# A change to a kernel

A Trainium2 kernel in raw Bass. Each change is traced through the code before it is run; then its result is given, and at the end why.

## The inputs

From the reference program:

~~~python
kernel_name = 'mk_adaln_d1_jaxref_r4_c55e5d'
_drawn_inputs = setup_inputs
def setup_inputs(seed: int=0):
    np.random.seed(seed)
    _w = jnp.asarray
    def _L0_attn_setup():
        import jax, jax.numpy as jnp
        import numpy as np
        B, T = (4, 512)
        D_MODEL = 256
        N_HEADS = 8
        HEAD_DIM = 64
        KV_LRANK = 64
        def _orthogonalize_per_head(w):
            chunks = w.reshape(N_HEADS, HEAD_DIM, D_MODEL)
            def ns(m):
                A = m @ m.T
                Bm = 1.5 * jnp.eye(HEAD_DIM, dtype=m.dtype) - 0.5 * A
                return Bm @ m
            return jax.vmap(ns)(chunks).reshape(w.shape)
        key = jax.random.key(seed)
        ks = jax.random.split(key, 6)
        def lin(k, out_dim, in_dim):
            bound = 1.0 / np.sqrt(in_dim)
            return jax.random.uniform(k, (out_dim, in_dim), jnp.float32, -bound, bound)
        Wq = _orthogonalize_per_head(lin(ks[0], N_HEADS * HEAD_DIM, D_MODEL))
        return {'x': jax.random.normal(ks[1], (B, T, D_MODEL), jnp.float32), 'Wq': Wq, 'Wkv_down': lin(ks[2], KV_LRANK, D_MODEL), 'Wk_up': lin(ks[3], N_HEADS * HEAD_DIM, KV_LRANK), 'Wv_up': lin(ks[4], N_HEADS * HEAD_DIM, KV_LRANK), 'Wo': lin(ks[5], D_MODEL, N_HEADS * HEAD_DIM)}
    _L0_attn_in = _L0_attn_setup()
    def _L0_ffn_setup():
        import jax, jax.numpy as jnp
        import numpy as np
        R = 64
        key = jax.random.key(seed)
        k1, k2, k3 = jax.random.split(key, 3)
        B, S, D_IN, D_OUT = (8, 1024, 256, 256)
        x = jax.random.normal(k1, (B, S, D_IN), dtype=jnp.float32)
        weight = jax.random.normal(k2, (D_OUT, D_IN), dtype=jnp.float32) * (1.0 / np.sqrt(D_IN))
        disha = jax.random.normal(k3, (R, D_OUT), dtype=jnp.float32) * 0.01
        return {'x': x, 'weight': weight, 'disha': disha}
    _L0_ffn_in = _L0_ffn_setup()
    _L0_c = _w((lambda *s: np.random.randn(*s).astype(np.float32) * 0.05)(16, 256))
    _L0_wmod = _w((lambda *s: np.random.randn(*s).astype(np.float32) * 0.05)(256, 6 * 256) * 256 ** (-0.5))
    _d = {'L0_attn_x': _L0_attn_in['x'], 'L0_attn_Wq': _L0_attn_in['Wq'], 'L0_attn_Wkv_down': _L0_attn_in['Wkv_down'], 'L0_attn_Wk_up': _L0_attn_in['Wk_up'], 'L0_attn_Wv_up': _L0_attn_in['Wv_up'], 'L0_attn_Wo': _L0_attn_in['Wo'], 'L0_ffn_weight': _L0_ffn_in['weight'], 'L0_ffn_disha': _L0_ffn_in['disha'], 'L0_c': _L0_c, 'L0_wmod': _L0_wmod}
    _x0 = _d['L0_attn_x']
    _d['L0_attn_x'] = jax.random.normal(jax.random.fold_in(jax.random.key(seed), 1), (16, 1024, 256), dtype=_x0.dtype)
    del _x0
    return _d
def setup_inputs(seed=0):
    import zlib
    import numpy as np
    out = dict(_drawn_inputs(seed))
    spreads = {}
    factors = {'L0_attn_Wq': 8.0,
     'L0_attn_Wkv_down': 8.0,
     'L0_attn_Wk_up': 8.0,
     'L0_attn_Wv_up': 8.0,
     'L0_attn_Wo': 8.0,
     'L0_ffn_weight': 5.997,
     'L0_ffn_disha': 37.496}
    for name, (base, spread) in spreads.items():
        noise = np.random.default_rng([zlib.crc32(name.encode()), seed]).standard_normal(out[name].shape)
        drawn = base * np.exp(spread * noise) if base else spread * noise
        out[name] = jnp.asarray(drawn.astype(out[name].dtype))
    for name, factor in factors.items():
        out[name] = (out[name] * factor).astype(out[name].dtype)
    return out
~~~

## The kernel

This version passes the check below. Parts that the changes do not touch are left out, as marked.

~~~python
from contextlib import ExitStack
from functools import lru_cache
import concourse.bass as bass
from concourse import mybir
P = 128
ALU = mybir.AluOpType
ACT = mybir.ActivationFunctionType
AX_X = mybir.AxisListType.X
F32 = mybir.dt.float32
F32R = mybir.dt.float32r
B, T, D = 16, 1024, 256
H, HD, R = 8, 64, 64
PAIRS = H // 2
HALF = T // 2
NT = T // P
NF = D // P
STEPS = H * NT
SCALE = float(HD) ** -0.5
EPS = 1e-5
GATE_FLOOR = 0.25
CHUNKS = 4
CT = NT // CHUNKS
RING = 4
ADDS = NT - 1
QUARTERS = 4
QR, QC = P // QUARTERS, T // QUARTERS
GROUPS = STEPS // NT
SPREAD_LAG, RECIP_LAG, OUT_LAG, BACK_LAG, MIX_LAG = 1, 2, 2, 3, 5
MIXED = 2
MAX_LAG = 48
AHEAD_LOAD, AHEAD_STATS, AHEAD_APPLY = 44, (48, 49, 50, 51), 53
NEXT_LOAD, NEXT_STATS, NEXT_APPLY = 61, (0, 1, 2, 3), 4
HALVES = (tuple(range(NT // 2, NT)), tuple(range(NT // 2)))
OUT_GATES_LOAD, OUT_GATE, OUT_HI, OUT_LO = 44, 52, 54, (56, 59)
FFN_GATE, FFN_HI, FFN_LO = (1, 8), (3, 9), (3, 11)
PLAN = {
    "query": (40, 42, 50, 58, STEPS, STEPS + 2, STEPS + 4, STEPS + 6),
    "norm_t": (8, 10, 16, 18),
    "latent": (26, 32),
    "values_t": (54, 60),
    "mixed_hi": (9, 16, 24, 40),
    "mixed_lo": (10, 17, 25, 41),
    "out_proj": (12, 14, 20, 22, 30, 36, 44, 46),
    "norm2": (16, 25, 38, 49),
    "norm2_t": (24, 34, 48, 56),
    "h2_split": (25, 35, 49, 57),
    "ffn": (28, 38, 52, 62),
}
def step_of(kind, i):
    if kind in PLAN:
        return PLAN[kind][i]
    return {
        "max_row": STEPS - NT + 1 + NT * i,
        "denominator": NT * (i + 1) + 3,
    }[kind]
LAST = {
    "mixed_hi": (1, 2, 5, 6),
    "mixed_lo": (1, 2, 5, 6),
    "out_proj": (2, 3, 4, 4, 8, 8, 10, 10),
    "norm2": (4, 5, 9, 11),
    "norm2_t": (7, 9, 12, 13),
    "h2_split": (7, 9, 12, 13),
    "ffn": (9, 11, 14, 15),
}
FIRST = {
    "norm_t": (1, 2, 3, 4),
    "latent": (6, 8),
    "query": (10, 12, 50, 58) + PLAN["query"][4:],
    "wo_t": (49, 51),
    "gate": (52,),
    "wo_fold": (53, 55, 56, 59),
    "values_t": (54, 60),
    "weight_t": (61, 62),
}
FOLDS = {"wo_t": (2, 1), "gate": (1, 1), "wo_fold": (4, 1), "weight_t": (2, 1)}
PIECES = {"norm_t": (2 * NF, 1), "latent": (2, 1), "values_t": (2, 1), "query": (2 * PAIRS, 1), "max_row": (GROUPS, 1),
          "denominator": (GROUPS, 0), "out_proj": (NT, -1), "norm2_t": (CHUNKS, -1), "ffn": (CHUNKS, -1)}
class Slot:
    def __init__(self, c, par, has_nn=True, has_n=True, has_c=True, has_o=True):
        self.c, self.n, self.o = c, c + 1, c - 1
        self.par = par
        self.has_nn, self.has_n, self.has_c, self.has_o = has_nn, has_n, has_c, has_o
        self.pieces = self._pieces()
    def _batch(self, which):
        return {1: (self.n, self.has_n), 0: (self.c, self.has_c), -1: (self.o, self.has_o)}[which]
    def step(self, kind, i):
        if kind in LAST and not self.has_c:
            return LAST[kind][i]
        if kind in FIRST and self.c < 0:
            return FIRST[kind][i]
        return step_of(kind, i)
    def _pieces(self):
        found = []
        for rank, (kind, (count, which)) in enumerate([*PIECES.items(), *(FOLDS.items() if self.c < 0 else ())]):
            for i in range(count):
                s = self.step(kind, i)
                w = which
                if s >= STEPS:
                    s, w = s - STEPS, which - 1
                batch, there = self._batch(w)
                if there:
                    found.append((s, rank, kind, i, w))
        return sorted(found)
    def at(self, s):
        return [(kind, i, self._batch(w)[0], w) for (t, _, kind, i, w) in self.pieces if t == s]
    def rooms(self):
        return FIRST_ROOMS if self.c < 0 else (0,) if self.has_c else LAST_ROOMS
    def place(self, kind, i):
        at = [(k, j) for (_, _, k, j, _) in self.pieces].index((kind, i))
        rooms = self.rooms()
        room = rooms[at % len(rooms)]
        return room, self.used(room) + at // len(rooms)
    def used(self, room):
        count = 0
        for c in range(-1, self.c):
            z = flagged(c)
            if room in z.rooms():
                count += len(range(z.rooms().index(room), len(z.pieces), len(z.rooms())))
        return count
    def max_item(self, s):
        if s >= MAX_LAG:
            return (self.n, s - MAX_LAG) if self.has_n else None
        return (self.c, STEPS - MAX_LAG + s) if self.has_c else None
@lru_cache(None)
def flagged(c):
    return Slot(c, c % 2, has_nn=c + 2 < B, has_n=c + 1 < B, has_c=0 <= c < B, has_o=c > 0)
FIRST_ROOMS = (0, 1, 2, 3)
LAST_ROOMS = (0, 4, 5, 6, 7, 2, 3)
ROOMS = 8
def first(z):
    return z.n == 0
def run_slots(eng, body):
    for c in range(-1, B + 1):
        body(flagged(c))
def need(eng, sem, count):
    if count > 0:
        eng.wait_ge(sem, count)
def need_alone(eng, sem, count):
    need(eng, sem, count)
    eng.nop(nofuse=True)
def adaln_block(nc, x, wq, wkv_down, wk_up, wv_up, wo, weight, disha, c, wmod, out):
    gates_dram = nc.dram_tensor("gates_scratch", [B, 2 * D], F32, kind="Internal").ap()
    recip_dram = nc.dram_tensor("recip_scratch", [2, T], F32, kind="Internal").ap()
    with ExitStack() as ctx:
        def sb(name, shape, dt=F32):
            return ctx.enter_context(nc.sbuf_tensor(name, shape, dt))
        def psum(name, shape):
            return ctx.enter_context(nc.psum_tensor(name, shape, F32))
        def sem(name):
            return ctx.enter_context(nc.semaphore(name))
        ps_scores = psum("ps_score", [P, T])
        ps_max = [psum(f"ps_max{i}", [P, T]) for i in range(2)]
        ps_mix = psum("ps_mix", [P, HALF])
        ps_side = psum("ps_side", [P, HALF])
        ps_score = [ps_scores[:, i * HALF:(i + 1) * HALF] for i in range(2)]
# ... lines 156 to 182 left out
        query = sb("query", [P, H, T], F32R)
        query_m = sb("query_m", [P, 2, T], F32R)
        neg_max = sb("neg_max", [P, STEPS])
        max_row = [sb(f"max_row{i}", [NT, P], F32R) for i in range(2)]
        probs = sb("probs", [P, RING, T])
        prob_sum = [sb(f"prob_sum{i}", [P, T]) for i in range(2)]
        recip = sb("recip", [P, HALF])
        denoms = sb("denoms", [P, HALF // R])
        denoms_r = sb("denoms_r", [P, HALF // R])
        prob_total = recip
        mixed = [sb(f"mixed{i}", [P, PAIRS, T]) for i in range(2)]
        mixed_hi = sb("mixed_hi", [P, PAIRS, CT * P], F32R)
        mixed_lo = sb("mixed_lo", [P, PAIRS, CT * P], F32R)
        x_mid = [sb(f"x_mid{i}", [P, CT, D]) for i in range(CHUNKS)]
        stats2 = [sb(f"stats2_{i}", [P, CT, 6]) for i in range(2)]
        moments2 = [sb(f"moments2_{i}", [P, CT, 2]) for i in range(2)]
        rstd2 = [sb(f"rstd2_{i}", [P, 3, CT]) for i in range(2)]
        x_norm2 = sb("x_norm2", [P, CT, D])
        gates = sb("gates", [P, 2, D])
        h2_t = sb("h2_t", [P, NF, CT * P])
        h2_hi = sb("h2_hi", [P, NF, CT * P], F32R)
        h2_lo = sb("h2_lo", [P, NF, CT * P], F32R)
        w_ffn_gated = x_norm2[:, :, :]
        stage = [m[:, :, :].rearrange("p a t -> p (a t)") for m in mixed]
        s_wmod = stage[0][:, 0:3072].rearrange("p (k n) -> p k n", k=NF)
        s_wo = stage[0][:, 3072:4096].rearrange("p (k n) -> p k n", k=NF)
        s_wq = stage[1][:, 0:1024].rearrange("p (k n) -> p k n", k=PAIRS)
# ... lines 210 to 222 left out
        def full(eng, z, kind, i, wait=need):
            room, count = z.place(kind, i)
            wait(eng, side_full[room], count + 1)
        def drained(eng, z, kind, i, wait=need):
            room, count = z.place(kind, i)
            wait(eng, side_drained[room], count + 1)
        def last_full(eng, z):
            for room in flagged(z.c - 1).rooms():
                need(eng, side_full[room], z.used(room))
        def last_drained(eng, z):
            for room in flagged(z.c - 1).rooms():
                need(eng, side_drained[room], z.used(room))
        def mixed_parts(z, i):
            if not z.has_c and i % 2:
                return [query_m[:, j, :].rearrange("p (k n) -> p k n", k=PAIRS) for j in range(2)]
            return mixed_hi[:, :, :], mixed_lo[:, :, :]
        def h2_parts(z, g):
            if not z.has_c and g % 2:
                return [t[:, :, 0:CT * P] for t in (h_whole, h_hi, h_lo)]
            return h2_t[:, :, :], h2_hi[:, :, :], h2_lo[:, :, :]
        def group_queries(g):
            p, half = divmod(g, 2)
            return query[:, 2 * p:2 * p + 2, half * HALF:(half + 1) * HALF]
        def normed2(z, g):
            if not z.has_c and g % 2:
                return values[0][:, :, :].rearrange("p k n -> p (k n)").rearrange("p (j d) -> p j d", j=CT)
            return x_norm2[:, :, :]
# ... lines 250 to 263 left out
        x_mid_loaded = [sem(f"x_mid_loaded{i}") for i in range(CHUNKS)]
# ... lines 265 to 274 left out
        side_drained = [sem(f"side_drained{r}") for r in range(ROOMS)]
# ... lines 276 to 282 left out
        mixed_split = sem("mixed_split")
        w_ffn_hi_done = sem("w_ffn_hi_done")
        w_ffn_split = sem("w_ffn_split")
        h2_hi_done = sem("h2_hi_done")
        h2_split = sem("h2_split")
        query_hi_done = sem("query_hi_done")
        key_hi_done = sem("key_hi_done")
        adds_done = sem("adds_done")
# ... lines 291 to 304 left out
        stats2_steps = sem("stats2_steps")
        rstd2_steps = sem("rstd2_steps")
        x_normed2 = sem("x_normed2")
# ... lines 308 to 395 left out
        def _(pe):
# ... lines 397 to 419 left out
            def project(side, rows, cols):
                products = [(w, h, f) for f in range(NF) for w, h in ((w_in_hi, h_hi), (w_in_hi, h_lo), (w_in_lo, h_hi))]
                for j, (w, h, f) in enumerate(products):
                    last = nc.tensor.matmul(side[:, :], w[:, f, rows], h[:, f, cols],
                                            start=(j == 0), stop=(j == len(products) - 1))
                return last
            def mix(z, s):
# ... lines 427 to 431 left out
                        need(pe, side_drained[1], z.used(1))
                for j in range(2):
                    last = nc.tensor.matmul(ps_mix[j * R:j * R + R, :], values[par][:, k, :],
                                     probs[:, s % RING, j * HALF:(j + 1) * HALF],
                                     start=(k == 0), stop=(k == NT - 1))
                if k == NT - 1:
                    last.then_inc(group_done, 1)
            def scores(z, s):
                g, k = divmod(s, NT)
# ... lines 441 to 477 left out
            def side_work(z, s):
                for kind, i, b, w in z.at(s):
# ... lines 480 to 521 left out
                    elif kind == "out_proj":
                        if i == 0:
                            need(pe, w_out_split, len(OUT_LO) * (b + 1))
                        g, j = divmod(i, CT)
                        need(pe, mixed_split, CHUNKS * b + g + 1)
                        need(pe, side_drained[room], count)
                        m_hi, m_lo = mixed_parts(z, g)
                        products = [(mp, wp, p) for p in range(PAIRS)
                                    for mp, wp in ((m_hi, w_out_hi), (m_lo, w_out_hi), (m_hi, w_out_lo))]
                        for q, (mp, wp, p) in enumerate(products):
                            last = nc.tensor.matmul(side[:, 0:D], mp[:, p, j * P:(j + 1) * P],
                                                    wp[:, p, :], start=(q == 0), stop=(q == len(products) - 1))
                    elif kind == "norm2_t":
                        need(pe, x_normed2, NT * b + CT * (i + 1))
                        need(pe, side_drained[room], count)
# ... lines 537 to 592 left out
            def slot(z):
                for s in range(STEPS):
                    scores(z, s)
                    maximum(z, s)
                    mixes(z, s)
                    side_work(z, s)
            run_slots(pe, slot)
        @block.scalar
        def _(act):
            act.wait_ge(c_loaded, 32)
            nc.scalar.activation(s_silu[:, 0, :, :], s_c, ACT.Exp, scale=-1.0).then_inc(exp_c_made, 1)
            def split_h2(z, g):
                drained(act, z, "norm2_t", g)
                old = g - 1 if z.has_c else g - 2
                if old >= 0:
                    full(act, z, "ffn", old)
                else:
                    last_full(act, z)
                whole, hi, lo = h2_parts(z, g)
                nc.scalar.activation(hi, whole, ACT.Copy).then_inc(h2_hi_done, 1)
            act.wait_ge(fold_a_kept, 6)
            nc.scalar.activation(w_in_hi[:, :, :], s_w_in, ACT.Copy).then_inc(w_hi_done, 1)
            def slot(z):
                for s in range(STEPS):
                    if z.has_c:
                        old = s - RING
                        go, ko = divmod(old, NT)
                        need(act, adds_done, ADDS * (GROUPS * z.c + go) + max(ko, 1))
                        for half in range(2):
                            need(act, scores_ready, 2 * (STEPS * z.c + s) + half + 1)
                            nc.scalar.activation(probs[:, s % RING, half * HALF:(half + 1) * HALF], ps_score[half],
                                                 ACT.Exp, scale=SCALE).then_inc(exps_done, 1)
                    if s % NT == 2 and (z.has_o if s < NT else z.has_c):
                        g, zg = (s // NT - 1, z) if s >= NT else (GROUPS - 1, flagged(z.o))
                        p, half = divmod(g, 2)
                        need(act, group_done, GROUPS * zg.c + g + 1)
                        nc.scalar.activation(mixed[zg.par][:, p, half * HALF:(half + 1) * HALF], ps_mix[:, :],
                                             ACT.Copy).then_inc(group_evacuated, 1)
                    if s == FFN_HI[z.has_c] and z.has_o:
                        need(act, ffn_gated, z.o + 1)
                        nc.scalar.activation(w_ffn_hi[:, :, :], w_ffn_gated, ACT.Copy).then_inc(w_ffn_hi_done, 1)
                    if s == OUT_HI and z.has_c:
                        need(act, out_gated, z.c + 1)
                        nc.scalar.activation(w_out_hi[:, :, :], w_out_gated[:, :, :], ACT.Copy).then_inc(w_out_hi_done, 1)
                    for g in range(CHUNKS):
                        if z.has_o and z.has_c and s == z.step("h2_split", g):
                            split_h2(z, g)
                    for g in range(CHUNKS):
                        if z.has_o and s == z.step("mixed_hi", g):
# ... lines 642 to 644 left out
                                need(act, group_mixed, GROUPS * (z.o + 1))
                            old = g - 1 if z.has_c else g - 2
                            if old >= 0:
                                for j in range(CT):
                                    full(act, z, "out_proj", CT * old + j)
                            else:
                                last_full(act, z)
                            nc.scalar.activation(mixed_parts(z, g)[0], mixed[1 - z.par][:, :, g * CT * P:(g + 1) * CT * P],
                                                 ACT.Copy).then_inc(mixed_hi_done, 1)
                    for kind, i, b, w in z.at(s):
                        room, count = z.place(kind, i)
                        side = rooms[room]
                        if kind == "query":
# ... lines 658 to 716 left out
        def _(pool):
# ... lines 718 to 724 left out
            def inverse_root(moments, rstd, steps, count):
                nc.gpsimd.tensor_scalar(rstd[:, 0, :], moments[:, :, 1], EPS, None, ALU.add).then_inc(steps, 1)
                nc.gpsimd.tensor_scalar(rstd[:, 2, :], moments[:, :, 0], -1.0, None, ALU.mult).then_inc(steps, 1)
                need(pool, steps, count + 2)
                n = rstd.shape[2]
                nc.gpsimd.tensor_tensor(out=rstd[:, 1, :], in0=rstd[:, 0, :], in1=minus_half[:, 0:n], op=ALU.pow).then_inc(steps, 1)
                need_alone(pool, steps, count + 3)
            def apply(n, part):
                tiles = HALVES[part]
                cols = slice(tiles[0], tiles[-1] + 1)
                need_alone(pool, stats1_steps, 2 * NT * n + NT * (part + 1))
                inverse_root(moments1[:, cols, :], rstd1[:, :, cols], rstd1_steps, 3 * (2 * n + part))
                for t in tiles:
                    nc.gpsimd.tensor_scalar(x_in[:, t, :], x_in[:, t, :], rstd1[:, 2, t:t + 1], rstd1[:, 1, t:t + 1],
                                            ALU.add, ALU.mult).then_inc(x_normed, 1)
# ... lines 740 to 754 left out
            def add_probs(z, s):
                g, k = divmod(s, NT)
                if k == 0:
                    return
                done = ADDS * (GROUPS * z.c + g) + k - 1
                total = prob_sum[g % 2]
                need(pool, exps_done, 2 * (STEPS * z.c + s + 1))
                if k > 1:
                    need(pool, adds_done, done)
                before = probs[:, (s - 1) % RING, :] if k == 1 else total[:, :]
                nc.gpsimd.tensor_tensor(out=total[:, :], in0=before, in1=probs[:, s % RING, :], op=ALU.add).then_inc(adds_done, 1)
            def slot(z):
                for s in range(STEPS):
                    if s == 0 and z.has_o:
                        add_probs(Slot(z.o, 1 - z.par), STEPS - 1)
                    if s > 0 and z.has_c:
                        add_probs(z, s - 1)
                    if s == NEXT_APPLY:
                        if z.has_o:
                            last_drained(pool, z)
                            nc.gpsimd.tensor_copy(mod2[:, :], mod_cols[:, z.o:z.o + 1, 4:8].rearrange("p b k -> p (b k)")).then_inc(mod2_set, 1)
                    if s == NEXT_APPLY and z.has_n:
                        if first(z):
                            apply(0, 0)
                        apply(z.n, 1)
                        last_drained(pool, z)
                        if first(z):
                            pool.wait_ge(mod_kept, 4)
                        nc.gpsimd.tensor_copy(mod1[:, :], mod_cols[:, z.n:z.n + 1, 0:4].rearrange("p b k -> p (b k)")).then_inc(mod1_set, 1)
                    if s == STEPS - 1 and first(z):
                        make_gates(z)
                    if s == (STEPS - 1 if first(z) else AHEAD_APPLY) and z.has_nn:
                        apply(z.n + 1, 0)
                    if s == FFN_GATE[z.has_c] and z.has_o:
                        need(pool, gates_loaded, 16 * (z.o + 1))
                        last_full(pool, z)
                        if z.o == 0:
                            for k in range(NF):
                                drained(pool, flagged(-1), "weight_t", k)
                        nc.gpsimd.tensor_tensor(out=w_ffn_gated[:, :, :], in0=w_ffn[:, :, :],
                                                in1=gates[:, 1:2, :].broadcast_to([P, NF, D]), op=ALU.mult).then_inc(ffn_gated, 1)
                    if s == OUT_GATE and z.has_c:
                        need(pool, gates_loaded, 16 * (z.c + 1))
                        if z.has_o:
                            full(pool, z, "out_proj", NT - 1)
                        else:
                            for i in range(4):
                                drained(pool, flagged(-1), "wo_fold", i)
                        nc.gpsimd.tensor_tensor(out=w_out_gated[:, :, :], in0=w_out[:, :, :],
                                                in1=gates[:, 0:1, :].broadcast_to([P, PAIRS, D]), op=ALU.mult).then_inc(out_gated, 1)
                    for g in range(CHUNKS):
                        if z.has_o and s == z.step("norm2", g):
                            old = g - 1 if z.has_c else g - 2
                            if old >= 0:
                                full(pool, z, "norm2_t", old, need_alone)
                            need_alone(pool, stats2_steps, 2 * (NT * z.o + CT * (g + 1)))
                            inverse_root(moments2[g % 2], rstd2[g % 2], rstd2_steps, 3 * (CHUNKS * z.o + g))
                            for j in range(CT):
                                nc.gpsimd.tensor_scalar(normed2(z, g)[:, j, :], x_mid[g][:, j, :], rstd2[g % 2][:, 2, j:j + 1],
                                                        rstd2[g % 2][:, 1, j:j + 1], ALU.add, ALU.mult).then_inc(x_normed2, 1)
            run_slots(pool, slot)
        @block.vector
        def _(dve):
            def statistics(n, part, i):
                t = HALVES[part][i]
                if i == 0:
                    need(dve, x_loaded[part], 16 * (n + 1))
                nc.vector.bn_stats(stats1[:, t, :], x_in[:, t, :]).then_inc(stats1_steps, 1)
                need_alone(dve, stats1_steps, 2 * (NT * n + NT // 2 * part + i) + 1)
                nc.vector.bn_aggr(moments1[:, t, :], stats1[:, t, :]).then_inc(stats1_steps, 1)
# ... lines 825 to 849 left out
            def divide(z, s):
                for kind, i, b, w in z.at(s - RECIP_LAG):
                    if kind == "denominator" and z.has_c:
                        need(dve, denoms_spread, 16 * QUARTERS * (GROUPS * b + i + 1))
                        need(dve, recips_out, 16 * (GROUPS * b + i))
                        nc.vector.reciprocal(denoms_r[:, :], denoms[:, :]).then_inc(recips_done, 1)
                zb = z if s >= MIX_LAG else flagged(z.c - 1)
                for kind, i, b, w in zb.at((s - MIX_LAG) % STEPS):
                    if kind == "denominator" and zb.has_c:
                        need(dve, recips_back, 32 * (GROUPS * b + i + 1))
                        need(dve, group_evacuated, GROUPS * b + i + 1)
                        mpar = zb.par if w == 0 else 1 - zb.par
                        p, half = divmod(i, 2)
                        raw = mixed[mpar][:, p, half * HALF:(half + 1) * HALF]
                        nc.vector.tensor_tensor(raw, raw, recip[:, :], ALU.mult).then_inc(group_mixed, 1)
            def divide_last(z, s):
                for kind, i, b, w in z.at(s):
                    if kind == "denominator" and not z.has_c:
                        room, count = z.place(kind, i)
                        need(dve, side_full[room], count + 1)
                        for q in range(CT):
                            cols = slice(q * QC, (q + 1) * QC)
                            done = recips_done if q < CT - 1 else side_drained[room]
                            nc.vector.reciprocal(recip[:, cols], rooms[room][:, cols]).then_inc(done, 1)
                        need(dve, group_evacuated, GROUPS * (b + 1))
                        for q in range(CT):
                            raw = mixed[1 - z.par][:, PAIRS - 1, HALF + q * QC:HALF + (q + 1) * QC]
                            if q < CT - 1:
                                need_alone(dve, recips_done, GROUPS * b + i + 1 + q)
                            else:
                                need_alone(dve, side_drained[room], count + 1)
                            nc.vector.tensor_tensor(raw, raw, recip[:, q * QC:(q + 1) * QC], ALU.mult).then_inc(group_mixed, 1)
            dve.wait_ge(w_hi_done, 1)
            nc.vector.tensor_tensor(w_in_lo[:, :, :], s_w_in, w_in_hi[:, :, :].bitcast(F32), ALU.subtract).then_inc(w_split, 1)
            def slot(z):
                for s in range(STEPS):
# ... lines 886 to 892 left out
                    if s == FFN_LO[z.has_c] and z.has_o:
                        need(dve, w_ffn_hi_done, z.o + 1)
                        nc.vector.tensor_tensor(w_ffn_lo[:, :, :], w_ffn_gated, w_ffn_hi[:, :, :].bitcast(F32),
                                                ALU.subtract).then_inc(w_ffn_split, 1)
                    if s in OUT_LO and z.has_c:
                        need(dve, w_out_hi_done, z.c + 1)
# ... lines 899 to 901 left out
                    for g in range(CHUNKS):
                        if z.has_o and s == z.step("mixed_lo", g):
                            need(dve, mixed_hi_done, CHUNKS * z.o + g + 1)
                            hi, lo = mixed_parts(z, g)
                            nc.vector.tensor_tensor(lo, mixed[1 - z.par][:, :, g * CT * P:(g + 1) * CT * P],
                                                    hi.bitcast(F32), ALU.subtract).then_inc(mixed_split, 1)
                    for kind, i, b, w in z.at(s - 1):
                        if kind == "norm_t":
# ... lines 910 to 912 left out
                            cols = slice(half * HALF, (half + 1) * HALF)
                            nc.vector.tensor_tensor(h_lo[:, f, cols], h_whole[:, i % 2, :], h_hi[:, f, cols].bitcast(F32),
                                                    ALU.subtract).then_inc(h_split, 1)
                    if z.has_n and not first(z) and s in NEXT_STATS:
                        statistics(z.n, 1, NEXT_STATS.index(s))
                    for i, t in enumerate(AHEAD_STATS):
                        if z.has_nn and s == (STEPS - 1 if first(z) else t):
                            statistics(z.n + 1, 0, i)
                    for g in range(CHUNKS):
                        if z.has_o and s == z.step("h2_split", g):
                            need(dve, h2_hi_done, CHUNKS * z.o + g + 1)
                            whole, hi, lo = h2_parts(z, g)
                            nc.vector.tensor_tensor(lo, whole, hi.bitcast(F32), ALU.subtract).then_inc(h2_split, 1)
                    for kind, i, b, w in z.at(s):
                        room, count = z.place(kind, i)
# ... lines 928 to 936 left out
                        elif kind == "latent":
                            need(dve, key_hi_done, 4 * b + 2 * (i + 1))
                            cols = slice(i * HALF, (i + 1) * HALF)
                            nc.vector.tensor_tensor(key_lo[1 - z.par][:, cols], side,
                                                    key_hi[1 - z.par][:, cols].bitcast(F32), ALU.subtract).then_inc(side_drained[room], 1)
                        elif kind == "weight_t":
                            need(dve, side_full[room], count + 1)
                            nc.vector.tensor_tensor(w_ffn[:, i, :], side[:, 0:D], s_disha, ALU.add).then_inc(side_drained[room], 1)
                        elif kind == "out_proj":
                            g, j = divmod(i, CT)
                            need(dve, side_full[room], count + 1)
                            need(dve, x_mid_loaded[g], 16 * (b + 1))
                            nc.vector.tensor_tensor(x_mid[g][:, j, :], side[:, 0:D], x_mid[g][:, j, :], ALU.add).then_inc(side_drained[room], 1)
                            need(dve, side_drained[room], count + 1)
                            if g >= 2:
                                need(dve, rstd2_steps, 3 * (CHUNKS * b + g - 1))
                            nc.vector.bn_stats(stats2[g % 2][:, j, :], x_mid[g][:, j, :]).then_inc(stats2_steps, 1)
                            need_alone(dve, stats2_steps, 2 * (NT * b + i) + 1)
                            nc.vector.bn_aggr(moments2[g % 2][:, j, :], stats2[g % 2][:, j, :]).then_inc(stats2_steps, 1)
                        elif kind == "ffn":
                            need(dve, side_full[room], count + 1)
                            nc.vector.tensor_tensor(x_mid[i][:, :, :], side.rearrange("p (j d) -> p j d", j=CT),
                                                    x_mid[i][:, :, :], ALU.add).then_inc(side_drained[room], 1)
            run_slots(dve, slot)
_INS = ['L0_attn_x', 'L0_attn_Wq', 'L0_attn_Wkv_down', 'L0_attn_Wk_up', 'L0_attn_Wv_up', 'L0_attn_Wo',
        'L0_ffn_weight', 'L0_ffn_disha', 'L0_c', 'L0_wmod']
_OUTS = [((B, T, D), 'float32')]
def kernel(**inputs):
# ... lines 965 to 970 left out
    for name in _INS:
        a = _np.ascontiguousarray(inputs[name])
        arrays[f"in_{name}_dram"] = a
        args.append(nc.dram_tensor(f"in_{name}_dram", a.shape, _mybir.dt.from_np(a.dtype), kind="ExternalInput").ap())
    for i, (shape, dtype) in enumerate(_OUTS):
        dt = _mybir.dt.from_np(_np.dtype(dtype))
        args.append(nc.dram_tensor(f"out_{i}_dram", shape, dt, kind="ExternalOutput").ap())
# ... lines 978 to 982 left out
~~~

## The check

Each version is built for the chip and then run in the instruction-level simulator with its race detector on. The run must end, and the outputs must be finite and agree with the reference within bounds. A version can fail by a data race, a semaphore race, a deadlock, NaN or inf, wrong values, a read of memory that it has not written, or a refusal by the build. The simulator fills memory that was never written with NaN and refuses most reads of bytes that still belong to an earlier tile.

## Change 1, to the kernel above

~~~diff
--- before.py
+++ after.py
@@ -20,43 +20,43 @@
 GATE_FLOOR = 0.25
 CHUNKS = 4
 CT = NT // CHUNKS
-RING = 4
+RING = 6
 ADDS = NT - 1
 QUARTERS = 4
 QR, QC = P // QUARTERS, T // QUARTERS
 GROUPS = STEPS // NT
-SPREAD_LAG, RECIP_LAG, OUT_LAG, BACK_LAG, MIX_LAG = 1, 2, 2, 3, 5
-MIXED = 2
+SPREAD_LAG, RECIP_LAG, OUT_LAG, BACK_LAG, MIX_LAG = 1, 2, 2, 3, 4
+MIXED = 4
 MAX_LAG = 48
-AHEAD_LOAD, AHEAD_STATS, AHEAD_APPLY = 44, (48, 49, 50, 51), 53
-NEXT_LOAD, NEXT_STATS, NEXT_APPLY = 61, (0, 1, 2, 3), 4
+AHEAD_LOAD, AHEAD_STATS, AHEAD_APPLY = 22, (29, 33, 37, 41), 43
+NEXT_LOAD, NEXT_STATS, NEXT_APPLY = 47, (1, 1, 1, 1), 2
 HALVES = (tuple(range(NT // 2, NT)), tuple(range(NT // 2)))
-OUT_GATES_LOAD, OUT_GATE, OUT_HI, OUT_LO = 44, 52, 54, (56, 59)
-FFN_GATE, FFN_HI, FFN_LO = (1, 8), (3, 9), (3, 11)
+OUT_GATES_LOAD, OUT_GATE, OUT_HI, OUT_LO = 8, 27, 45, (45, 49)
+FFN_GATE, FFN_HI, FFN_LO = (1, 3), (3, 5), (3, 5)
 PLAN = {
-    "query": (40, 42, 50, 58, STEPS, STEPS + 2, STEPS + 4, STEPS + 6),
-    "norm_t": (8, 10, 16, 18),
-    "latent": (26, 32),
-    "values_t": (54, 60),
-    "mixed_hi": (9, 16, 24, 40),
-    "mixed_lo": (10, 17, 25, 41),
-    "out_proj": (12, 14, 20, 22, 30, 36, 44, 46),
-    "norm2": (16, 25, 38, 49),
-    "norm2_t": (24, 34, 48, 56),
-    "h2_split": (25, 35, 49, 57),
-    "ffn": (28, 38, 52, 62),
+    "query": (32, 36, 40, 44, 48, 52, STEPS, STEPS + 4),
+    "norm_t": (8, 12, 16, 20),
+    "latent": (24, 28),
+    "values_t": (42, 46),
+    "mixed_hi": (6, 11, 15, 23),
+    "mixed_lo": (9, 13, 17, 25),
+    "out_proj": (10, 14, 22, 30),
+    "norm2": (11, 19, 35, 51),
+    "norm2_t": (18, 34, 50, 56),
+    "h2_split": (21, 37, 53, 57),
+    "ffn": (26, 38, 54, 62),
 }
 def step_of(kind, i):
     if kind in PLAN:
         return PLAN[kind][i]
     return {
-        "max_row": STEPS - NT + 1 + NT * i,
-        "denominator": NT * (i + 1) + 3,
+        "max_row": STEPS - NT + 5 + NT * i,
+        "denominator": NT * (i + 1) + 1,
     }[kind]
 LAST = {
     "mixed_hi": (1, 2, 5, 6),
     "mixed_lo": (1, 2, 5, 6),
-    "out_proj": (2, 3, 4, 4, 8, 8, 10, 10),
+    "out_proj": (2, 4, 8, 10),
     "norm2": (4, 5, 9, 11),
     "norm2_t": (7, 9, 12, 13),
     "h2_split": (7, 9, 12, 13),
@@ -65,7 +65,7 @@
 FIRST = {
     "norm_t": (1, 2, 3, 4),
     "latent": (6, 8),
-    "query": (10, 12, 50, 58) + PLAN["query"][4:],
+    "query": (10, 12, 50, 52, 57, 58) + PLAN["query"][6:],
     "wo_t": (49, 51),
     "gate": (52,),
     "wo_fold": (53, 55, 56, 59),
@@ -74,7 +74,7 @@
 }
 FOLDS = {"wo_t": (2, 1), "gate": (1, 1), "wo_fold": (4, 1), "weight_t": (2, 1)}
 PIECES = {"norm_t": (2 * NF, 1), "latent": (2, 1), "values_t": (2, 1), "query": (2 * PAIRS, 1), "max_row": (GROUPS, 1),
-          "denominator": (GROUPS, 0), "out_proj": (NT, -1), "norm2_t": (CHUNKS, -1), "ffn": (CHUNKS, -1)}
+          "denominator": (GROUPS, 0), "out_proj": (CHUNKS, -1), "norm2_t": (CHUNKS, -1), "ffn": (CHUNKS, -1)}
 class Slot:
     def __init__(self, c, par, has_nn=True, has_n=True, has_c=True, has_o=True):
         self.c, self.n, self.o = c, c + 1, c - 1
@@ -190,7 +190,7 @@
         denoms = sb("denoms", [P, HALF // R])
         denoms_r = sb("denoms_r", [P, HALF // R])
         prob_total = recip
-        mixed = [sb(f"mixed{i}", [P, PAIRS, T]) for i in range(2)]
+        mixed = sb("mixed", [P, 2 * PAIRS + 3, HALF])
         mixed_hi = sb("mixed_hi", [P, PAIRS, CT * P], F32R)
         mixed_lo = sb("mixed_lo", [P, PAIRS, CT * P], F32R)
         x_mid = [sb(f"x_mid{i}", [P, CT, D]) for i in range(CHUNKS)]
@@ -203,7 +203,7 @@
         h2_hi = sb("h2_hi", [P, NF, CT * P], F32R)
         h2_lo = sb("h2_lo", [P, NF, CT * P], F32R)
         w_ffn_gated = x_norm2[:, :, :]
-        stage = [m[:, :, :].rearrange("p a t -> p (a t)") for m in mixed]
+        stage = [probs[:, 2:, :].rearrange("p a t -> p (a t)"), mixed[:, :, :].rearrange("p a t -> p (a t)")]
         s_wmod = stage[0][:, 0:3072].rearrange("p (k n) -> p k n", k=NF)
         s_wo = stage[0][:, 3072:4096].rearrange("p (k n) -> p k n", k=NF)
         s_wq = stage[1][:, 0:1024].rearrange("p (k n) -> p k n", k=PAIRS)
@@ -240,6 +240,13 @@
             if not z.has_c and g % 2:
                 return [t[:, :, 0:CT * P] for t in (h_whole, h_hi, h_lo)]
             return h2_t[:, :, :], h2_hi[:, :, :], h2_lo[:, :, :]
+        def mixed_block(par, p, half):
+            base, count = (0, PAIRS + 1) if half == 0 else (PAIRS + 1, PAIRS + 2)
+            return mixed[:, base + (count - 1 - p if par else p), :]
+        def mixed_chunk(par, g):
+            base, count = (0, PAIRS + 1) if g < CHUNKS // 2 else (PAIRS + 1, PAIRS + 2)
+            at = base + (count - PAIRS if par else 0)
+            return mixed[:, at:at + PAIRS, (g % 2) * CT * P:(g % 2 + 1) * CT * P]
         def group_queries(g):
             p, half = divmod(g, 2)
             return query[:, 2 * p:2 * p + 2, half * HALF:(half + 1) * HALF]
@@ -432,7 +439,7 @@
                         need(pe, side_drained[1], z.used(1))
                 for j in range(2):
                     last = nc.tensor.matmul(ps_mix[j * R:j * R + R, :], values[par][:, k, :],
-                                     probs[:, s % RING, j * HALF:(j + 1) * HALF],
+                                     probs[:, (STEPS * z.c + s) % RING, j * HALF:(j + 1) * HALF],
                                      start=(k == 0), stop=(k == NT - 1))
                 if k == NT - 1:
                     last.then_inc(group_done, 1)
@@ -522,15 +529,16 @@
                     elif kind == "out_proj":
                         if i == 0:
                             need(pe, w_out_split, len(OUT_LO) * (b + 1))
-                        g, j = divmod(i, CT)
-                        need(pe, mixed_split, CHUNKS * b + g + 1)
-                        need(pe, side_drained[room], count)
-                        m_hi, m_lo = mixed_parts(z, g)
+                        need(pe, mixed_split, CHUNKS * b + i + 1)
+                        need(pe, side_drained[room], count)
+                        m_hi, m_lo = mixed_parts(z, i)
                         products = [(mp, wp, p) for p in range(PAIRS)
                                     for mp, wp in ((m_hi, w_out_hi), (m_lo, w_out_hi), (m_hi, w_out_lo))]
-                        for q, (mp, wp, p) in enumerate(products):
-                            last = nc.tensor.matmul(side[:, 0:D], mp[:, p, j * P:(j + 1) * P],
-                                                    wp[:, p, :], start=(q == 0), stop=(q == len(products) - 1))
+                        for j in range(CT):
+                            for q, (mp, wp, p) in enumerate(products):
+                                pair = PAIRS - 1 - p if (1 - z.par) else p
+                                last = nc.tensor.matmul(side[:, j * D:(j + 1) * D], mp[:, p, j * P:(j + 1) * P],
+                                                        wp[:, pair, :], start=(q == 0), stop=(q == len(products) - 1))
                     elif kind == "norm2_t":
                         need(pe, x_normed2, NT * b + CT * (i + 1))
                         need(pe, side_drained[room], count)
@@ -620,19 +628,23 @@
                         need(act, adds_done, ADDS * (GROUPS * z.c + go) + max(ko, 1))
                         for half in range(2):
                             need(act, scores_ready, 2 * (STEPS * z.c + s) + half + 1)
-                            nc.scalar.activation(probs[:, s % RING, half * HALF:(half + 1) * HALF], ps_score[half],
+                            nc.scalar.activation(probs[:, (STEPS * z.c + s) % RING, half * HALF:(half + 1) * HALF], ps_score[half],
                                                  ACT.Exp, scale=SCALE).then_inc(exps_done, 1)
                     if s % NT == 2 and (z.has_o if s < NT else z.has_c):
                         g, zg = (s // NT - 1, z) if s >= NT else (GROUPS - 1, flagged(z.o))
                         p, half = divmod(g, 2)
                         need(act, group_done, GROUPS * zg.c + g + 1)
-                        nc.scalar.activation(mixed[zg.par][:, p, half * HALF:(half + 1) * HALF], ps_mix[:, :],
+                        if zg.has_o and p > half:
+                            need(act, mixed_split, CHUNKS * zg.o + 2 * (half + 1))
+                        nc.scalar.activation(mixed_block(zg.par, p, half), ps_mix[:, :],
                                              ACT.Copy).then_inc(group_evacuated, 1)
                     if s == FFN_HI[z.has_c] and z.has_o:
                         need(act, ffn_gated, z.o + 1)
                         nc.scalar.activation(w_ffn_hi[:, :, :], w_ffn_gated, ACT.Copy).then_inc(w_ffn_hi_done, 1)
                     if s == OUT_HI and z.has_c:
                         need(act, out_gated, z.c + 1)
+                        if z.has_o:
+                            full(act, z, "out_proj", CHUNKS - 1)
                         nc.scalar.activation(w_out_hi[:, :, :], w_out_gated[:, :, :], ACT.Copy).then_inc(w_out_hi_done, 1)
                     for g in range(CHUNKS):
                         if z.has_o and z.has_c and s == z.step("h2_split", g):
@@ -645,13 +657,13 @@
                                 need(act, group_mixed, GROUPS * (z.o + 1))
                             old = g - 1 if z.has_c else g - 2
                             if old >= 0:
-                                for j in range(CT):
-                                    full(act, z, "out_proj", CT * old + j)
+                                full(act, z, "out_proj", old)
                             else:
                                 last_full(act, z)
-                            nc.scalar.activation(mixed_parts(z, g)[0], mixed[1 - z.par][:, :, g * CT * P:(g + 1) * CT * P],
+                            nc.scalar.activation(mixed_parts(z, g)[0], mixed_chunk(1 - z.par, g),
                                                  ACT.Copy).then_inc(mixed_hi_done, 1)
-                    for kind, i, b, w in z.at(s):
+                    late = z.has_c and s % MIXED == 2
+                    for kind, i, b, w in z.at(s - 1) * (z.has_c and s % MIXED == 3) + z.at(s) * (not late):
                         room, count = z.place(kind, i)
                         side = rooms[room]
                         if kind == "query":
@@ -761,8 +773,9 @@
                 need(pool, exps_done, 2 * (STEPS * z.c + s + 1))
                 if k > 1:
                     need(pool, adds_done, done)
-                before = probs[:, (s - 1) % RING, :] if k == 1 else total[:, :]
-                nc.gpsimd.tensor_tensor(out=total[:, :], in0=before, in1=probs[:, s % RING, :], op=ALU.add).then_inc(adds_done, 1)
+                now = STEPS * z.c + s
+                before = probs[:, (now - 1) % RING, :] if k == 1 else total[:, :]
+                nc.gpsimd.tensor_tensor(out=total[:, :], in0=before, in1=probs[:, now % RING, :], op=ALU.add).then_inc(adds_done, 1)
             def slot(z):
                 for s in range(STEPS):
                     if s == 0 and z.has_o:
@@ -795,9 +808,7 @@
                                                 in1=gates[:, 1:2, :].broadcast_to([P, NF, D]), op=ALU.mult).then_inc(ffn_gated, 1)
                     if s == OUT_GATE and z.has_c:
                         need(pool, gates_loaded, 16 * (z.c + 1))
-                        if z.has_o:
-                            full(pool, z, "out_proj", NT - 1)
-                        else:
+                        if not z.has_o:
                             for i in range(4):
                                 drained(pool, flagged(-1), "wo_fold", i)
                         nc.gpsimd.tensor_tensor(out=w_out_gated[:, :, :], in0=w_out[:, :, :],
@@ -860,7 +871,7 @@
                         need(dve, group_evacuated, GROUPS * b + i + 1)
                         mpar = zb.par if w == 0 else 1 - zb.par
                         p, half = divmod(i, 2)
-                        raw = mixed[mpar][:, p, half * HALF:(half + 1) * HALF]
+                        raw = mixed_block(mpar, p, half)
                         nc.vector.tensor_tensor(raw, raw, recip[:, :], ALU.mult).then_inc(group_mixed, 1)
             def divide_last(z, s):
                 for kind, i, b, w in z.at(s):
@@ -873,7 +884,7 @@
                             nc.vector.reciprocal(recip[:, cols], rooms[room][:, cols]).then_inc(done, 1)
                         need(dve, group_evacuated, GROUPS * (b + 1))
                         for q in range(CT):
-                            raw = mixed[1 - z.par][:, PAIRS - 1, HALF + q * QC:HALF + (q + 1) * QC]
+                            raw = mixed_block(1 - z.par, PAIRS - 1, 1)[:, q * QC:(q + 1) * QC]
                             if q < CT - 1:
                                 need_alone(dve, recips_done, GROUPS * b + i + 1 + q)
                             else:
@@ -903,7 +914,7 @@
                         if z.has_o and s == z.step("mixed_lo", g):
                             need(dve, mixed_hi_done, CHUNKS * z.o + g + 1)
                             hi, lo = mixed_parts(z, g)
-                            nc.vector.tensor_tensor(lo, mixed[1 - z.par][:, :, g * CT * P:(g + 1) * CT * P],
+                            nc.vector.tensor_tensor(lo, mixed_chunk(1 - z.par, g),
                                                     hi.bitcast(F32), ALU.subtract).then_inc(mixed_split, 1)
                     for kind, i, b, w in z.at(s - 1):
                         if kind == "norm_t":
@@ -913,8 +924,9 @@
                             cols = slice(half * HALF, (half + 1) * HALF)
                             nc.vector.tensor_tensor(h_lo[:, f, cols], h_whole[:, i % 2, :], h_hi[:, f, cols].bitcast(F32),
                                                     ALU.subtract).then_inc(h_split, 1)
-                    if z.has_n and not first(z) and s in NEXT_STATS:
-                        statistics(z.n, 1, NEXT_STATS.index(s))
+                    for i, t in enumerate(NEXT_STATS):
+                        if z.has_n and not first(z) and s == t:
+                            statistics(z.n, 1, i)
                     for i, t in enumerate(AHEAD_STATS):
                         if z.has_nn and s == (STEPS - 1 if first(z) else t):
                             statistics(z.n + 1, 0, i)
@@ -943,16 +955,17 @@
                             need(dve, side_full[room], count + 1)
                             nc.vector.tensor_tensor(w_ffn[:, i, :], side[:, 0:D], s_disha, ALU.add).then_inc(side_drained[room], 1)
                         elif kind == "out_proj":
-                            g, j = divmod(i, CT)
                             need(dve, side_full[room], count + 1)
-                            need(dve, x_mid_loaded[g], 16 * (b + 1))
-                            nc.vector.tensor_tensor(x_mid[g][:, j, :], side[:, 0:D], x_mid[g][:, j, :], ALU.add).then_inc(side_drained[room], 1)
+                            need(dve, x_mid_loaded[i], 16 * (b + 1))
+                            nc.vector.tensor_tensor(x_mid[i][:, :, :], side.rearrange("p (j d) -> p j d", j=CT),
+                                                    x_mid[i][:, :, :], ALU.add).then_inc(side_drained[room], 1)
                             need(dve, side_drained[room], count + 1)
-                            if g >= 2:
-                                need(dve, rstd2_steps, 3 * (CHUNKS * b + g - 1))
-                            nc.vector.bn_stats(stats2[g % 2][:, j, :], x_mid[g][:, j, :]).then_inc(stats2_steps, 1)
-                            need_alone(dve, stats2_steps, 2 * (NT * b + i) + 1)
-                            nc.vector.bn_aggr(moments2[g % 2][:, j, :], stats2[g % 2][:, j, :]).then_inc(stats2_steps, 1)
+                            if i >= 2:
+                                need(dve, rstd2_steps, 3 * (CHUNKS * b + i - 1))
+                            for j in range(CT):
+                                nc.vector.bn_stats(stats2[i % 2][:, j, :], x_mid[i][:, j, :]).then_inc(stats2_steps, 1)
+                                need_alone(dve, stats2_steps, 2 * (NT * b + CT * i + j) + 1)
+                                nc.vector.bn_aggr(moments2[i % 2][:, j, :], stats2[i % 2][:, j, :]).then_inc(stats2_steps, 1)
                         elif kind == "ffn":
                             need(dve, side_full[room], count + 1)
                             nc.vector.tensor_tensor(x_mid[i][:, :, :], side.rearrange("p (j d) -> p j d", j=CT),
~~~

### Trace

1. Hunks in order.
   - Constants: `RING` 6, `MIX_LAG` 4, `MIXED` 4, and new load, stats, gate and `PLAN` steps.
   - `LAST`/`FIRST`/`PIECES`: `out_proj` has 4 pieces and `query` has new steps.
   - `mixed` becomes one [128, 11, 512] tensor, and `stage` is laid over `probs[:, 2:]` and `mixed`.
   - New `mixed_block` and `mixed_chunk`.
   - `mix`, `exp` and `add_probs` index `probs` by `STEPS * z.c + s`.
   - PE `out_proj` writes both halves of a side bank and permutes `wp`.
   - ACT: evacuation waits on `mixed_split`, `OUT_HI` waits on the last `out_proj`, and drains of steps 2 mod 4 are put off one step.
   - Pool: `OUT_GATE` loses a wait.
   - DVE: `mixed` views, `NEXT_STATS` loop, whole-chunk `out_proj` drain.

2. Space. `probs` goes from 16 to 24 KiB a partition. `mixed` goes from 32 KiB to 11*512*4 = 22 KiB. The sum falls by 2 KiB. `stage[0]` still has 4*1024 = 4096 columns and `stage[1]` has 5632, enough for the slices shown.

3. Probability ring. 64 % 6 = 4, so a local index would break at a batch edge; all four users now take the global one. For c=1, s=0, slot 64%6=4 last held step 58. `old = -6` gives go=-1, ko=2, hence `adds_done >= 7*7+2`, which is the add of step 58. At ko=0, `max(ko, 1)` waits for the add that reads steps 0 and 1. The other reader is PE's mix. `mixes` and `scores` are left out, so its exact steps are not visible; the moved ACT drain suggests batches at s%4==2. If a batch holds s-5..s-2 or s-4..s-1, exp(s) replaces s-6, mixed four steps earlier and before scores(s). The Trainium skill's TensorE page states that MATMULs complete in program order, so `scores_ready` would carry that order. Nothing printed contradicts it.

4. Do `mixed` blocks of two batches collide? In half 0, even batches use block p (0..3) and odd ones 4-p (4..1). An odd p=0 takes free block 4; p=1 takes block 3, still the old p=3. `if zg.has_o and p > half` waits for `mixed_split` 4o+2, both chunks of half 0. In half 1, base 5 and six blocks: even 5..8, odd 10..7, so p=0 and 1 are free, and p>=2 waits for 4o+4. `mixed_split` follows the DVE subtract, which itself waited for ACT's hi copy. At step 26 (group 2) chunks 0 and 1 were split at 9 and 13; at step 50 chunk 3 was split at 25. Ordered, with no cycle.

5. Does the reversed order reach the weights? For odd parity `mixed_chunk` starts at block 1, or 7 in half 1, so position q holds pair 3-q. `pair = PAIRS - 1 - p if (1 - z.par) else p` uses the parity of batch o, as does `mixed_chunk(1 - z.par, g)`. Columns (g%2)*256 agree with half g//2.

6. The `out_proj` bank. j=0 runs all 12 products and stops, then j=1 starts in the other 256 columns. By the skill's PSUM page, a start clears the bank's bits but not its data; j=0 is complete, so nothing later adds to it. The DVE drain has one PSUM input and one SBUF input, shape [128, 2, 256]. `stats2_steps` rises by two per j, and `2 * (NT * b + CT * i + j) + 1` matches. `rstd2_steps` 3*(4b+i-1) is the end of root i-2.

7. Removed wait at `OUT_GATE` (27). Could Pool overwrite `w_out_gated` while DVE still forms the previous low part? `out_proj` 0 at 10 waits `w_out_split` 2*(o+1); DVE drains it and raises `stats2_steps`, on which Pool's `norm2` 0 waits at 11. That chain orders the write. The outputs `w_out_hi` and `w_out_lo` are protected by the new `full(act, z, "out_proj", CHUNKS - 1)` and `w_out_hi_done`.

8. The delayed ACT drain. With one room in a full slot, a second piece at the same step 2 mod 4, behind one that ACT drains, would hang: PE would want the drain before scores(s+1), and ACT would drain only after exp(s+1). The pieces at 2 mod 4 are 10, 14, 18, 22, 26, 30, 34, 38, 42, 46, 50, 54, 62, one each; no piece falls on 3 mod 4. Steps 62 and 63 are both served at 63, so none is lost at the edge. In the first and last slots `late` is False. `norm2_t` 18, 34, 50 drain at 19, 35, 51, before `h2_split` 21, 37, 53.

9. Early query pieces. Query g overwrites a region read by scores of group g until step 8g+7. Steps 32, 36, 40, 44, 48, 52, 64, 68 all exceed 7, 15, 23, 31, 39, 47, 55, 63. Max rows at 61+8i come after their items (55+8i) and before scores at 64+8i. The buffer of row i-2 is last used at 55+8i.

10. Chunk chain. `mixed_hi` 1, 2, 3 at 11, 15, 23 wait for `out_proj` at 10, 14, 22. `norm2` 1, 2, 3 at 19, 35, 51 wait for transposes at 18, 34, 50. `h2_split` 1, 2, 3 at 37, 53, 57 wait for ffn at 26, 38, 54. The FFN gate writes `x_norm2` at 3 and its readers run at 5; Pool's `norm2` at 11 waits on later DVE statistics, behind `w_ffn_lo`. Gates load at 8, after the FFN gate at 3; its own wait is not printed.

11. Last slot. The denominator now sits at step 1, so DVE may block in `divide_last` on `group_evacuated` until ACT reaches step 2. ACT's evacuation stands before its `mixed_hi` 1. PE's `out_proj` 0 at step 2 needs DVE's step 1, but `slot` calls `mixes` before `side_work`, so a batch at step 2 or earlier breaks the cycle. A final batch at step 3 would hang; that line is left out.

12. Staging reuse. `probs[2]` is first written at c=0, s=2, after PE's `wo_t` and gate pieces of the preparatory slot in PE order. `mixed` is first written at s=10; DVE's `s_disha` read at 61-62 precedes the max work behind group 1's scores. Hidden staging names cannot be checked further.

13. Weighing: every printed hazard has a closing line. The riskiest new access is the evacuation into a shared `mixed` block, closed by `need(act, mixed_split, CHUNKS * zg.o + 2 * (half + 1))`. The remaining exposure is the unseen batching of `mixes` in the ring and in the last slot. The forecast is a pass.

Verdict before the run: it passes the check (chance of passing: 75 in 100).

### Result

The version failed with a data race.

~~~text
RaceCondition: Single-core race (core 0)
WRITE(x_norm2) without proper synchronization with prior op READ(x_norm2) which is DVE instruction #2441, but this WRITE is only synchronized with DVE instructions through #2440.
Prior Instruction I-38812 : DVE TensorTensor wait:S[w_ffn_hi_done]>=16 out=[dt.float32r@w_ffn_lo_set:[[512, 128], [1, 512]]] in=[dt.float32@x_norm2_set:[[512, 128], [1, 512]], dt.float32@w_ffn_hi_set:[[512, 128], [1, 512]]] op=AluOpType.subtract  update:S[w_ffn_split]++1
Current Instruction I-33525 :  PL TensorScalarPtr out=[dt.float32@x_norm2_set:[[512, 128], [1, 256]]] in=[dt.float32@x_mid0_set:[[512, 128], [1, 256]], dt.float32@rstd2_0_set+4:[[6, 128], [1, 1]], dt.float32@rstd2_0_set+2:[[6, 128], [1, 1]]] op0=AluOpType.add reverse0=False op1=AluOpType.mult reverse1=False apply_transpose=False is_tensor_scalar_addr=False is_scalar_tensor_tensor=False is_tensor_tensor_scan=False negate_second_output=False  update:S[x_normed2]++1
~~~

## Trying a fix

Pool's `norm2` 0 writes `x_norm2` from `x_mid0` while DVE's `w_ffn_lo` subtract, #2441, still reads it as `w_ffn_gated`. The prior line's `w_ffn_hi_done` >= 16 gives z.o = 15: the last slot. Pool writes at step 4 after `stats2_steps` >= 2*(8*15+2) = 244. Formerly `LAST` put the second `out_proj` tile at 3, drained after the subtract at `FFN_LO` 3. The new `LAST` row `(2, 4, 8, 10)` drains the whole chunk at 2, so count 244 comes before the subtract; #2440 is likely its `bn_aggr`. Step 10 checked full slots only, where the drain at 10 follows the subtract at 5. Pool needs the subtract's completion. Waiting on `w_ffn_split` at the write supplies it without moving pieces or rooms. Other printed `norm2` writes wait for transposes or use `values[0]`.

~~~diff
--- before.py
+++ after.py
@@ -819,4 +819,6 @@
                             if old >= 0:
                                 full(pool, z, "norm2_t", old, need_alone)
+                            if g == 0:
+                                need(pool, w_ffn_split, z.o + 1)
                             need_alone(pool, stats2_steps, 2 * (NT * z.o + CT * (g + 1)))
                             inverse_root(moments2[g % 2], rstd2[g % 2], rstd2_steps, 3 * (CHUNKS * z.o + g))
~~~

`w_ffn_split` rises once a batch on the reading subtract, so z.o + 1 covers #2441 and, behind it, ACT's high copy. The subtract needs only the Pool gate at step 1 and ACT's step 3, so Pool waiting at 4 closes no printed cycle. The next increment follows a later Pool gate. No space is added. The run had reached the last slot; a second fault in its left-out drains or rooms is the main risk. Chance of passing: 85 in 100.

The patched version passed the check.

The pass confirms the missing wait: the patch cures the race and keeps the new schedule, though it was not run on a chip. Only Pool's overlap with the subtract goes; in full slots the statistics already imply the order. Putting `out_proj` 0 at step 3 in `LAST` is another place, untested. "The subtract needs only the Pool gate at step 1 and ACT's step 3" is false: DVE first passes its own steps 1 and 2, which wait for PE.

## Why change 1 failed

Engines run in parallel and only semaphores order them, as the Trainium skill's overview states. A count that stands in for a read protects it only if it is raised after that read. Before the change, the second tile's statistics came behind the subtract in the slot body, so they ordered it by accident of schedule. A chip run could overwrite weights still being read (not run).

The trace in hindsight. Step 10 went wrong. It closed the `x_norm2` reuse with "Pool's `norm2` at 11 waits on later DVE statistics, behind `w_ffn_lo`". That holds in a full slot and was assumed for the last slot too. Putting the old `(2, 3, 4, 4, 8, 8, 10, 10)` beside the new `(2, 4, 8, 10)` would have shown the statistics moving ahead of `FFN_LO`. Step 11 did visit the last slot but looked only for a deadlock among the denominator, the mix and `out_proj` 0, not at the reuse of `x_norm2`.

Step 3 also misstates a distance. With the batch window s-5..s-2, exp(s) can replace a tile mixed one step earlier, not four. The batch still precedes scores(s), so its conditional conclusion is unchanged. Step 13's claim that every printed hazard has a closing line falls with step 10.

To carry over. When a change merges or moves pieces in a schedule, recheck each buffer reuse ordered only through another operation's count, separately for each kind of slot (first, full and last). Confirm that the count awaited is still reached after the last read.
